# A change to a kernel

A Trainium2 kernel in raw Bass. Each change is traced through the code before it is run; then its result is given, and at the end why.

## The inputs

The reference program's inputs, by name, type and shape:

~~~text
x: float32 [32, 32, 512]
cond_128: float32 [32, 128]
fside_S_0: float32 [32]
L0_cond_weight: float32 [32, 8, 9]
L0_cond_c_weight: float32 [32, 128]
L0_ffn_w_gate: float32 [8, 170, 64]
L0_ffn_w_up: float32 [8, 170, 64]
L0_ffn_w_down: float32 [8, 64, 170]
L1_cond_W0: float32 [128, 128]
L1_cond_b0: float32 [128]
L1_cond_W1: float32 [128, 128]
L1_cond_b1: float32 [128]
L1_cond_W2: float32 [128, 8]
L1_cond_b2: float32 [8]
L1_cond_weight: float32 [8, 32, 32, 1]
L1_cond_bias_k: float32 [8, 32]
L1_ffn_gate_w: float32 [32, 512]
L1_ffn_expert_w: float32 [32, 512, 512]
L1_ffn_expert_b: float32 [32, 512]
~~~

## The kernel

This version passes the check below. Parts that the changes do not touch are left out, as marked.

~~~python
import concourse.bass as bass
from concourse import mybir
from contextlib import ExitStack
F32 = mybir.dt.float32
F32R = mybir.dt.float32r
BF16 = mybir.dt.bfloat16
I32 = mybir.dt.int32
U32 = mybir.dt.uint32
ALU = mybir.AluOpType
ACT = mybir.ActivationFunctionType
AX = mybir.AxisListType
P = 128
NB, CH, D = 32, 32, 512
TOK = NB * CH
NT = TOK // P
NPT = P // CH
R = D // P
TAPS = 9
QW = P + 2
OCT = 8
IN8, HID8, OUT8 = D // OCT, 170, D // OCT
OB = P // OCT
HC = -(-HID8 // OB)
HALF = TOK // 2
TPH = NT // 2
BW = HC * IN8
KC = 8
E = 32
DC = D // P
U = 8
NW = 2 * U
EARLY, MIDDLE = 3, 12
LAG = 5
XU = 2
G0 = E // U - 1
CHUNKS = TOK // P
XMAX = 16
PADROW = 1 << 20
C_ID, C_IO, C_MK, C_TRI, C_THR, C_ONE = 0, 128, 160, 164, 196, 204
CF_W = C_ONE + P
B_UP, B_ONE = 0, P
CB_W = 2 * P
GROUPS = {
    "nets": (("cond", NB), ("cwt", CH), ("w0", P), ("w1", P), ("w2", KC), ("b01", 2), ("rows", CH + KC)),
    "mix": (("perm", OCT * P // 2), ("wrep", CH * KC), ("bkr", KC)),
    "kept": (("cbf", CB_W // 2), ("gwt", DC * E), ("rec", NT * 2 * 4)),
}
NETS, MIX, KEPT = (sum(w for _, w in GROUPS[g]) for g in ("nets", "mix", "kept"))
def split(ap, group):
    out, at = [], 0
    for _, w in GROUPS[group]:
        out.append(ap[:, at:at + w])
        at += w
    return out
def build_adaln_ffn(nc, a):
    ctx = ExitStack()
    with ctx:
        def dram(name, shape, dt):
            return nc.dram_tensor(name, shape, dt, kind="Internal").ap()
# ... lines 60 to 63 left out
        def region(size):
            at = cur[0]
            cur[0] += -(-size // 32) * 32
            assert cur[0] <= nc.sbuf_usable_end, (cur[0], nc.sbuf_usable_end)
            return at
        def put(name, shape, dt, at):
            return nc.alloc_sbuf_tensor_at(name, shape, dt, offset=at)
        def own(name, shape, dt):
            n = 4 if dt != BF16 else 2
            for s in shape[1:]:
                n *= s
            return put(name, shape, dt, region(n))
        class Cursor:
            def __init__(self, at, size):
                self.at, self.end = at, at + size
            def put(self, name, shape, dt):
                n = 4 if dt != BF16 else 2
                for s in shape[1:]:
                    n *= s
                t = put(name, shape, dt, self.at)
                self.at += -(-n // 32) * 32
                assert self.at <= self.end, name
                return t
        MB = R * HC * P * 4
        YB = R * TOK * 4
# ... lines 89 to 106 left out
        su = Cursor(r_h, 2 * HC * HALF * 4)
        xp = su.put("xp", [P, NB, QW], F32)
        base = su.put("base", [P, 3, BW], F32)
        wc = su.put("wc", [P, 3, P], F32)
        nets = su.put("nets", [P, NETS], F32)
        cb = su.put("cb", [P, NB, CH], F32)
# ... lines 113 to 121 left out
        perm, wrep, bkr = split(mix[:], "mix")
        perm = perm.bitcast(BF16).rearrange("p (k o) -> p k o", k=OCT)
        wrep = wrep.rearrange("p (o k) -> p o k", k=KC)
        prod = sw.put("prod", [P, CH, KC], F32)
# ... lines 126 to 164 left out
        before = own("before", [E, XMAX], F32)
        lst = own("lst", [1, 2 * XMAX + 1 + XMAX], F32)
        todo = own("todo", [1, 2 * XMAX + 1], I32)
        bank = [ctx.enter_context(nc.psum_tensor(f"bank{i}", [P, 512], F32)) for i in range(8)]
        CONV = bank[0:2]
        CBB = bank[2:4]
        PG, PU = bank[2:4], bank[5:7]
        PD = (bank[4], bank[7])
        G, UU, DN = bank[0:2], bank[2:4], bank[5:7]
        BY, BT = bank[4], bank[7]
        XT, RS = bank[0:2], bank[2:4]
        def LG(j):
            return DN[0] if j == TPH - 1 else G[0]
        def PS(j):
            return DN[0] if j in (TPH - 2, TPH - 1) else UU[0]
        def sem(name):
            return ctx.enter_context(nc.semaphore(name))
        wc_in, cf_in, nets_in, mix_in, sel_in, kept_in, eb_in, base_in = (
            sem(s) for s in ("wc_in", "cf_in", "nets_in", "mix_in", "sel_in", "kept_in", "eb_in", "base_in"))
        XPG = (0, 1, 2, 4, 8)
        xp_in = [sem(f"xp_in{g}") for g in range(len(XPG) - 1)]
        acc_in = sem("acc_in")
        pads_in = sem("pads_in")
        w_in = [sem(f"w_in{b}") for b in range(NW)]
        dve_chain, act_chain = sem("dve_chain"), sem("act_chain")
        ctx_mm, diag_done, cb_mm, cb_done = (sem(s) for s in ("ctx_mm", "diag_done", "cb_mm", "cb_done"))
        h1_mm, h1_done, h2_mm, h2_done = (sem(s) for s in ("h1_mm", "h1_done", "h2_mm", "h2_done"))
        att_mm, att_max, att_exp, att_done = (sem(s) for s in ("att_mm", "att_max", "att_exp", "att_done"))
        attx_mm, attx_done, mix_done = (sem(s) for s in ("attx_mm", "attx_done", "mix_done"))
        asum_done, scale_mm, tern_done = (sem(s) for s in ("asum_done", "scale_mm", "tern_done"))
        pg_mm, pg_done, pu_mm, pu_done, pd_mm, pd_done = (sem(s) for s in ("pg_mm", "pg_done", "pu_mm", "pu_done", "pd_mm", "pd_done"))
        conv_mm, convt_done, y0hi_done, y0lo_done = (sem(s) for s in ("conv_mm", "convt_done", "y0hi_done", "y0lo_done"))
        g_mm, u_mm, silu_done, h_done, hhi_done, hlo_done = (sem(s) for s in ("g_mm", "u_mm", "silu_done", "h_done", "hhi_done", "hlo_done"))
        d_mm, acc_done = sem("d_mm"), sem("acc_done")
        y_mm, y_done, yt_mm, yt_done, lg_mm = (sem(s) for s in ("y_mm", "y_done", "yt_mm", "yt_done", "lg_mm"))
        y_stored = [sem(f"y_stored{i}") for i in range(2)]
        gap_done, th_done, choice_done, pos_mm, slots_done, combt_done, eb_mm, acc2_done = (
            sem(s) for s in ("gap_done", "th_done", "choice_done", "pos_mm", "slots_done", "combt_done", "eb_mm", "acc2_done"))
        recs_out = sem("recs_out")
        cnt_mm, more_done, incl_mm, before_done, list_mm, todo_done = (
            sem(s) for s in ("cnt_mm", "more_done", "incl_mm", "before_done", "list_mm", "todo_done"))
        rec_in = [sem(f"rec_in{b}") for b in range(U)]
        yg_in = [sem(f"yg_in{b}") for b in range(U)]
        res_out = sem("res_out")
        yg_zero, pool_steps, sp_steps = sem("yg_zero"), sem("pool_steps"), sem("sp_steps")
        xt_mm, xt_done, r_mm, res_done = (sem(s) for s in ("xt_mm", "xt_done", "r_mm", "res_done"))
        out_base = sem("out_base")
        ident = cf[:, C_ID:C_ID + P]
        iota = cf[:, C_IO:C_IO + E]
        bmask = cf[:, C_MK:C_MK + NPT]
        ones = cf[:, C_ONE:C_ONE + P]
        block = ctx.enter_context(nc.Block())
        @block.sync
        def _(sp):
            sp.dma_start(wc[:], a["wc"]).then_inc(wc_in, 16)
            for n, (g0, g1) in enumerate(zip(XPG, XPG[1:])):
                sp.dma_start(xp[:, NPT * g0:NPT * g1], a["xp"][:, NPT * g0:NPT * g1]).then_inc(xp_in[n], 16)
                if n == 0:
                    sp.dma_start(base[:], a["base"]).then_inc(base_in, 16)
            sp.dma_start(sel[:], a["sel"]).then_inc(sel_in, 16)
            sp.dma_start(kept[:], a["kept"]).then_inc(kept_in, 16)
            sp.dma_start(eb[:], a["eb"]).then_inc(eb_in, 16)
            sp.dma_start(acc[:], a["x"].rearrange("(j p) d -> p j d", p=P)).then_inc(acc_in, 16)
            sp.dma_start(slots.rearrange("(c p e) w -> p c (e w)", p=P, e=E),
                         a["pads"].unsqueeze(1).to_broadcast([P, CHUNKS + 1, 4 * E])).then_inc(pads_in, 16)
            def load_w(e, b):
                for h_ in range(2):
                    sp.dma_start(wbuf[b][:, 2 * h_:2 * h_ + 2],
                                 a["w"][bass.ds(e, 1), :, 2 * h_:2 * h_ + 2].rearrange("a p c d -> p (a c) d")).then_inc(w_in[b], 16)
            def load_rec(chunk, e, b):
                sp.dma_start(rect[:, b], slots_v[bass.ds(chunk, 1), :, bass.ds(e, 1), :].rearrange("c p e w -> (c p) (e w)")).then_inc(rec_in[b], 16)
            sp.wait_ge(pd_mm, OCT)
            sp.wait_ge(mix_done, NT)
            for t in range(EARLY):
                load_w(t, t)
            def store_y(j):
                sp.wait_ge(y_done, j + 1)
                sp.dma_start(y_tab[P * j:P * (j + 1)], yv[:, j % 2]).then_inc(y_stored[j % 2], 16)
            def store_base(j):
                sp.wait_ge(acc2_done, j + 1)
                sp.dma_start(a["out"][P * j:P * (j + 1)], acc[:, j]).then_inc(out_base, 16)
            for j in range(NT):
                if j == TPH:
                    sp.wait_ge(u_mm, 2 * HC)
                    sp.wait_ge(g_mm, 2 * HC)
                if j >= TPH:
                    for t in range(EARLY, MIDDLE):
                        if (t - EARLY) * TPH // (MIDDLE - EARLY) == j - TPH:
                            load_w(t, t)
                store_y(j)
# ... lines 255 to 298 left out
        def _(pool):
            for g in range(NT):
                pool.wait_ge(y0hi_done, g + 1)
                nc.gpsimd.tensor_tensor(y0lo[:, :, P * g:P * (g + 1)], convt[:, g % 2], y0hi[:, :, P * g:P * (g + 1)].bitcast(F32), ALU.subtract).then_inc(y0lo_done, 1)
            pool.wait_ge(pads_in, 16)
            pool.wait_ge(kept_in, 16)
            for j in range(NT):
                pool.wait_ge(slots_done, j + 1)
                for k in range(2):
                    pool.indirect_dma_start(out=slots, out_offset=bass.IndirectOffsetOnAxis(ap=sid[:, j, k:k + 1], axis=0),
                                            in_=rec[:, j, k], in_offset=None).then_inc(recs_out, 16)
            pool.wait_ge(d_mm, NT)
            for b in range(U):
                nc.gpsimd.memset(yg[b][:], 0.0).then_inc(yg_zero, 1)
            pool.wait_ge(yg_zero, U)
            for i in range(2):
                pool.wait_ge(y_stored[i], NT // 2 * 16)
            last_token, last_row = pool.to_reg(TOK - 1), pool.to_reg(TOK + P - 1)
            def gather(n, b, used=None):
                pool.wait_ge(rec_in[b], n * 16)
                if used is not None:
                    pool.wait_ge(xt_mm, used)
                pool.sem_inc(pool_steps, 1)
                pool.indirect_dma_start(out=yg[b][:], out_offset=None, in_=y_tab,
                                        in_offset=bass.IndirectOffsetOnAxis(ap=rect[:, b, 0:1].bitcast(U32), axis=0),
                                        bounds_check=last_token, oob_is_err=False).then_inc(yg_in[b], 16)
            def scatter(t, b):
                pool.wait_ge(res_done, t + 1)
                if not (isinstance(t, int) and t == 0):
                    pool.wait_ge(res_out, t * 16)
                pool.sem_inc(pool_steps, 1)
                pool.indirect_dma_start(out=a["out"], out_offset=bass.IndirectOffsetOnAxis(ap=rect[:, b, 1:2].bitcast(U32), axis=0),
                                        in_=res[b][:], in_offset=None, compute_op=ALU.add,
                                        bounds_check=last_row).then_inc(res_out, 16)
            for t in range(U):
                gather(1, t)
                if t == LAG:
                    pool.wait_ge(out_base, 16 * (NT + 1))
                if t >= LAG:
                    scatter(t - LAG, t - LAG)
            with pool.Fori(0, G0) as g:
                for u in range(U):
                    gather(g + 2, u, g * U + (u + 1))
                    scatter(g * U + (U + u - LAG), (u - LAG) % U)
            for u in range(XU):
                gather(G0 + 2, u, E + u - U + 1)
                scatter(E + u - LAG, (u - LAG) % U)
            for t in range(E + XU - LAG, E + XU):
                scatter(t, t % U)
            pool.wait_ge(todo_done, 1)
            bodies = pool.value_load(todo[0:1, 2 * XMAX:2 * XMAX + 1], min_val=0, max_val=XMAX // XU - 1)
            with pool.If(bodies > 0):
                with pool.Fori(1, bodies + 1) as g:
                    for u in range(XU):
                        gather(g + (G0 + 2), u, g * XU + (E + u - XU + 1))
                    for u in range(XU):
                        scatter(g * XU + (E + u), u)
        @block.scalar
        def _(act):
            chain = [0]
            def link(ins):
                chain[0] += 1
                ins.then_inc(act_chain, 1)
                act.wait_ge(act_chain, chain[0])
            act.dma_start(nets[:], a["nets"]).then_inc(nets_in, 16)
            act.dma_start(cf[:], a["cf"]).then_inc(cf_in, 16)
            act.dma_start(mix[:], a["mix"]).then_inc(mix_in, 16)
            act.wait_ge(base_in, 16)
            for m in range(3):
                if m:
                    act.wait_ge(asum_done, m)
                nc.scalar.activation(low[:], base[:, m], ACT.Abs, accum_out=asum[:, m:m + 1]).then_inc(asum_done, 1)
            for hm, bcol, h, hd in ((h1_mm, 0, h1, h1_done), (h2_mm, 1, h2, h2_done)):
                act.wait_ge(hm, 1)
                nc.scalar.activation(h[:], BY[:, NB * bcol:NB * (bcol + 1)], ACT.Gelu, bias=b01[:, bcol:bcol + 1]).then_inc(hd, 1)
                if bcol == 0:
                    act.wait_ge(cb_mm, 1)
                    for h_ in range(2):
                        nc.scalar.activation(cb[:].rearrange("p n c -> p (n c)")[:, 512 * h_:512 * (h_ + 1)], CBB[h_][:], ACT.Copy).then_inc(cb_done, 1)
            def conv_hi(g):
                act.wait_ge(convt_done, g + 1)
                nc.scalar.activation(y0hi[:, :, P * g:P * (g + 1)], convt[:, g % 2], ACT.Copy).then_inc(y0hi_done, 1)
            def gate_table(k):
                act.wait_ge(pg_mm, k + 1)
                for h_ in range(2):
                    v = nc.scalar.activation(mg[:, 2 * h_:2 * h_ + 2, :, OB * k:OB * (k + 1)],
                                             PG[h_][:, 0:BW // 2].rearrange("p (r c o) -> p r c o", r=2, o=OB), ACT.Copy)
                v.then_inc(pg_done, 1)
            def down_table(k):
                act.wait_ge(pd_mm, k + 1)
                for h_, (c0, c1) in enumerate(((0, 6), (6, HC))):
                    v = nc.scalar.activation(md[:, c0:c1, OUT8 * k:OUT8 * (k + 1)],
                                             PD[h_][:, 0:(c1 - c0) * OUT8].rearrange("p (c o) -> p c o", o=OUT8), ACT.Copy)
                v.then_inc(pd_done, 1)
            conv_hi(0)
            for g in range(NT):
                gate_table(g)
                if g == 0:
                    conv_hi(1)
                if g + 2 < NT:
                    conv_hi(g + 2)
                if g == 1:
                    act.wait_ge(att_max, 1)
                    nc.scalar.activation(att[:], BY[0:NB, 64:64 + KC], ACT.Exp, bias=sm[:, 1:2], accum_out=sm[:, 2:3]).then_inc(att_exp, 1)
                if g == 4:
                    act.wait_ge(attx_mm, 1)
                    nc.scalar.activation(attx[:].rearrange("p g k -> p (g k)"), BT[:, 64:64 + NT * KC], ACT.Copy).then_inc(attx_done, 1)
            def silu(n):
                act.wait_ge(g_mm, n + 1)
                if n >= 2:
                    act.wait_ge(h_done, n - 1)
                nc.scalar.activation(stmp[:, n % 2], G[n % 2][:], ACT.Silu, scale=wsc[:, 0:1]).then_inc(silu_done, 1)
            def hid_hi(n):
                act.wait_ge(h_done, n + 1)
                nc.scalar.activation(hhi[:, n % HC], htmp[:, n % 2], ACT.Copy).then_inc(hhi_done, 1)
            def y_evac(j):
                act.wait_ge(y_mm, j + 1)
                if j == 0:
                    act.wait_ge(y0lo_done, NT)
                if j >= 2:
                    act.wait_ge(y_stored[j % 2], j // 2 * 16)
                    act.wait_ge(yt_mm, j - 1)
                nc.scalar.activation(yv[:, j % 2], BY[:], ACT.Identity, bias=aggb[:, j:j + 1]).then_inc(y_done, 1)
            def yt_evac(j):
                act.wait_ge(yt_mm, j + 1)
                if j >= 1:
                    act.wait_ge(lg_mm, j)
                nc.scalar.activation(yT[:].rearrange("p c t -> p (c t)"), BT[:], ACT.Copy).then_inc(yt_done, 1)
            def weight_tanh(j):
                act.wait_ge(gap_done, j + 1)
                nc.scalar.activation(th[:], gap[:], ACT.Tanh, scale=0.5).then_inc(th_done, 1)
            act.wait_ge(tern_done, 3)
            for half in range(2):
                for c in range(HC):
                    n = half * HC + c
                    silu(n)
                    if c >= 1:
                        hid_hi(n - 1)
                    if half == 0 and 1 <= c <= OCT:
                        down_table(c - 1)
                    if half == 1:
                        if c == 0:
                            y_evac(TPH - 1)
                        if c == 3:
                            yt_evac(TPH - 1)
                        if c == 6:
                            weight_tanh(TPH - 1)
                hid_hi(half * HC + HC - 1)
                for t in range(1, TPH):
                    j = half * TPH + t
                    y_evac(j - 1)
                    if t >= 2:
                        weight_tanh(j - 2)
                    yt_evac(j - 1)
                if half == 0:
                    weight_tanh(TPH - 2)
            y_evac(NT - 1)
            weight_tanh(NT - 2)
            yt_evac(NT - 1)
            weight_tanh(NT - 1)
            def evac(t, n, b, scattered=None):
                act.wait_ge(rec_in[b], n * 16)
                act.wait_ge(r_mm, t + 1)
                if scattered is not None:
                    act.wait_ge(res_out, scattered)
                nc.scalar.activation(res[b][:], RS[b % 2][:], ACT.Copy, scale=rect[:, b, 2:3].bitcast(F32)).then_inc(res_done, 1)
            for t in range(U):
                evac(t, 1, t)
            with act.Fori(0, G0) as g:
                for u in range(U):
                    evac(g * U + (U + u), g + 2, u, g * (16 * U) + 16 * (u + 1))
            for u in range(XU):
                evac(E + u, G0 + 2, u, 16 * (E + u - U + 1))
            act.wait_ge(todo_done, 1)
            bodies = act.value_load(todo[0:1, 2 * XMAX:2 * XMAX + 1], min_val=0, max_val=XMAX // XU - 1)
            with act.If(bodies > 0):
                with act.Fori(1, bodies + 1) as g:
# ... lines 476 to 478 left out
        def _(dve):
            chain = [0]
            def link(ins):
                chain[0] += 1
                ins.then_inc(dve_chain, 1)
                dve.wait_ge(dve_chain, chain[0])
# ... lines 485 to 488 left out
            dve.wait_ge(scale_mm, 1)
            nc.vector.tensor_scalar(wsc[:], BT[:, 32:35], 1.0 / (OCT * HID8 * IN8), None, ALU.mult).then_inc(dve_chain, 1)
            chain[0] += 1
            dve.wait_ge(dve_chain, chain[0])
            nc.vector.tensor_scalar(thr[:], wsc[:], 0.5, None, ALU.mult).then_inc(dve_chain, 1)
            nc.vector.tensor_scalar(nthr[:], wsc[:], -0.5, None, ALU.mult).then_inc(dve_chain, 1)
            nc.vector.tensor_tensor(sud[:], wsc[:, 1:2], wsc[:, 2:3], ALU.mult).then_inc(dve_chain, 1)
            chain[0] += 3
            dve.wait_ge(dve_chain, chain[0])
            def quantize(m):
                link(nc.vector.tensor_scalar(low[:], base[:, m], nthr[:, m:m + 1], None, ALU.is_lt))
                nc.vector.scalar_tensor_tensor(tern[:, m], base[:, m], thr[:, m:m + 1], low[:], ALU.is_gt, ALU.subtract).then_inc(tern_done, 1)
                dve.wait_ge(tern_done, m + 1)
            def conv_evac(g):
                dve.wait_ge(conv_mm, g + 1)
                if g == 0:
                    dve.wait_ge(cb_done, 2)
                if g >= 2:
                    dve.wait_ge(y0hi_done, g - 1)
                    dve.wait_ge(y0lo_done, g - 1)
                nc.vector.tensor_tensor(convt[:, g % 2].rearrange("p r (n c) -> p r n c", c=CH),
                                        CONV[g % 2][:].rearrange("p (n r c) -> p r n c", n=NPT, c=CH),
                                        cb[:, NPT * g:NPT * (g + 1)].unsqueeze(1).to_broadcast([P, R, NPT, CH]), ALU.add).then_inc(convt_done, 1)
            def up_table(k):
                dve.wait_ge(pu_mm, k + 1)
                for h_ in range(2):
                    v = nc.vector.tensor_copy(mu[:, 2 * h_:2 * h_ + 2, :, OB * k:OB * (k + 1)],
                                              PU[h_][:, 0:BW // 2].rearrange("p (r c o) -> p r c o", r=2, o=OB))
                v.then_inc(pu_done, 1)
            def mixed_kernel(t):
                link(nc.vector.tensor_tensor(prod[:], wrep, attx[:, t].unsqueeze(1).to_broadcast([P, CH, KC]), ALU.mult))
                link(nc.vector.tensor_reduce(aggt[:], prod[:], AX.X, ALU.add))
                nc.vector.tensor_tensor(bd[:, t].rearrange("p (b o) -> p b o", b=NPT),
                                        aggt[:].unsqueeze(1).to_broadcast([P, NPT, CH]),
                                        bmask.unsqueeze(2).to_broadcast([P, NPT, CH]), ALU.mult).then_inc(mix_done, 1)
                dve.wait_ge(mix_done, t + 1)
            quantize(0)
            conv_evac(0)
            quantize(1)
            conv_evac(1)
            for g in range(NT):
                up_table(g)
                if g + 2 < NT:
                    conv_evac(g + 2)
                if g == 0:
                    quantize(2)
                if g == 1:
                    dve.wait_ge(att_mm, 1)
                    link(nc.vector.reduce_max(sm[:, 0:1], BY[0:NB, 64:64 + KC], axis=AX.X))
                    nc.vector.tensor_scalar(sm[:, 1:2], sm[:, 0:1], -1.0, None, ALU.mult).then_inc(att_max, 1)
                if g == 2:
                    dve.wait_ge(att_exp, 1)
                    link(nc.vector.reciprocal(sm[:, 3:4], sm[:, 2:3]))
                    nc.vector.tensor_scalar(att[:], att[:], sm[:, 3:4], None, ALU.mult).then_inc(att_done, 1)
                if g == NT - 1:
                    dve.wait_ge(attx_done, 1)
                    dve.wait_ge(mix_in, 16)
                    link(nc.vector.tensor_tensor(prod[:, 0:NT, :], attx[:], bkr.unsqueeze(1).to_broadcast([P, NT, KC]), ALU.mult))
                    link(nc.vector.tensor_reduce(aggb[:], prod[:, 0:NT, :], AX.X, ALU.add))
            def hidden(n):
                dve.wait_ge(silu_done, n + 1)
                dve.wait_ge(u_mm, n + 1)
                if n >= 2:
                    dve.wait_ge(hhi_done, n - 1)
                    dve.wait_ge(hlo_done, n - 1)
                nc.vector.tensor_tensor(htmp[:, n % 2], UU[n % 2][:], stmp[:, n % 2], ALU.mult).then_inc(h_done, 1)
            def hid_lo(n):
                dve.wait_ge(hhi_done, n + 1)
                nc.vector.tensor_tensor(hlo[:, n % HC], htmp[:, n % 2], hhi[:, n % HC].bitcast(F32), ALU.subtract).then_inc(hlo_done, 1)
            def acc_evac(j):
                if j == 0:
                    dve.wait_ge(acc_in, 16)
                dve.wait_ge(d_mm, j + 1)
                nc.vector.scalar_tensor_tensor(acc[:, j], DN[j % 2][:], sud[:, 0:1], acc[:, j], ALU.mult, ALU.add).then_inc(acc_done, 1)
            def choose(j):
                dve.wait_ge(lg_mm, j + 1)
                link(nc.vector.max(mx[:], LG(j)[:, 0:E]))
                nc.vector.tensor_tensor(gap[:], mx[:, 0:1], mx[:, 1:2], ALU.subtract).then_inc(gap_done, 1)
                link(nc.vector.max_index(ix[:], mx[:], LG(j)[:, 0:E]))
                for k in range(2):
                    link(nc.vector.tensor_scalar(oh[:, k], iota, ix[:, k:k + 1], None, ALU.is_equal))
                link(nc.vector.tensor_tensor(amat[:, j], oh[:, 0], oh[:, 1], ALU.add))
            def weigh(j):
                dve.wait_ge(th_done, j + 1)
                for k, s in ((0, 0.5), (1, -0.5)):
                    link(nc.vector.tensor_scalar(rec[:, j, k, 2:3].bitcast(F32), th[:], s, 0.5, ALU.mult, ALU.add))
                link(nc.vector.tensor_scalar(comb[:], oh[:, 0], rec[:, j, 0, 2:3].bitcast(F32), None, ALU.mult))
                nc.vector.scalar_tensor_tensor(comb[:], oh[:, 1], rec[:, j, 1, 2:3].bitcast(F32), comb[:], ALU.mult, ALU.add).then_inc(choice_done, 1)
            def place(j):
                dve.wait_ge(pos_mm, j + 1)
                nc.vector.tensor_copy(combT[:], PS(j)[0:E, 64:64 + P]).then_inc(combt_done, 1)
                link(nc.vector.scalar_tensor_tensor(lg[:], PS(j)[:, E:2 * E], float(E), iota, ALU.mult, ALU.add))
                for k in range(2):
                    link(nc.vector.scalar_tensor_tensor(junk[:], iota, ix[:, k:k + 1], lg[:], ALU.is_equal, ALU.mult, accum_out=sidf[:, k:k + 1]))
                nc.vector.tensor_copy(sid[:, j], sidf[:]).then_inc(slots_done, 1)
                dve.wait_ge(slots_done, j + 1)
            def add_bias(j):
                dve.wait_ge(eb_mm, j + 1)
                nc.vector.tensor_tensor(acc[:, j], acc[:, j], BT[:], ALU.add).then_inc(acc2_done, 1)
            dve.wait_ge(kept_in, 16)
            for half in range(2):
                for c in range(HC):
                    n = half * HC + c
                    hidden(n)
                    if c >= 1:
                        hid_lo(n - 1)
                    if half == 0 and 1 <= c <= NT:
                        mixed_kernel(c - 1)
                    if half == 1:
                        if c == 2:
                            place(TPH - 2)
# ... lines 600 to 607 left out
                        if c == 10:
                            add_bias(TPH - 1)
                hid_lo(half * HC + HC - 1)
                for t in range(TPH):
                    j = half * TPH + t
                    if t >= 2:
                        choose(j - 2)
# ... lines 615 to 617 left out
                    acc_evac(j)
                if half == 0:
                    choose(TPH - 2)
                    weigh(TPH - 2)
# ... lines 622 to 629 left out
            def xt_evac(i, u, first=False):
                dve.wait_ge(xt_mm, i + 1)
                if not first:
                    dve.wait_ge(r_mm, i - 1)
                nc.vector.tensor_copy(xT[u % 2][:].rearrange("p c t -> p (c t)"), XT[u % 2][:]).then_inc(xt_done, 1)
            xt_evac(0, 0, True)
            xt_evac(1, 1, True)
            dve.wait_ge(cnt_mm, 1)
            link(nc.vector.tensor_copy(cnt[:], BY[0:E, 0:1]))
            nc.vector.tensor_scalar(junk[0:E, 0:8], cf[0:E, C_THR:C_THR + 8], cnt[:, 0:1], 0.0, ALU.is_lt, ALU.add, accum_out=more[:]).then_inc(more_done, 1)
            dve.wait_ge(incl_mm, 1)
            link(nc.vector.tensor_copy(incl[:], BY[0:E, 0:1]))
            nc.vector.tensor_scalar(before[:], iota[0:E, 0:XMAX], incl[:, 0:1], None, ALU.is_ge).then_inc(before_done, 1)
            dve.wait_ge(list_mm, 1)
            ends = lst[:, 2 * XMAX + 1:]
            link(nc.vector.tensor_copy(lst[:, 0:2 * XMAX + 1], BY[0:1, 0:2 * XMAX + 1]))
            link(nc.vector.tensor_scalar(ends, lst[:, 0:XMAX], float(E), None, ALU.is_ge))
            link(nc.vector.tensor_tensor(lst[:, 0:XMAX], lst[:, 0:XMAX], ends, ALU.subtract))
            link(nc.vector.scalar_tensor_tensor(lst[:, XMAX:2 * XMAX], iota[0:1, 0:XMAX], 1.0, lst[:, XMAX:2 * XMAX], ALU.add, ALU.subtract))
            link(nc.vector.scalar_tensor_tensor(junk[0:1, 0:XMAX], ends, float(CHUNKS), lst[:, XMAX:2 * XMAX], ALU.mult, ALU.max))
            link(nc.vector.tensor_copy(lst[:, XMAX:2 * XMAX], junk[0:1, 0:XMAX]))
            link(nc.vector.tensor_scalar(junk[0:1, 0:XMAX // XU - 1], cf[0:1, C_IO + XU:C_IO + XMAX:XU], lst[:, 2 * XMAX:2 * XMAX + 1], 0.0, ALU.is_lt, ALU.add,
                                         accum_out=lg[0:1, 0:1]))
            nc.vector.tensor_copy(todo[:, 2 * XMAX:2 * XMAX + 1], lg[0:1, 0:1]).then_inc(dve_chain, 1)
            chain[0] += 1
            link(nc.vector.tensor_copy(todo[:, 0:2 * XMAX], lst[:, 0:2 * XMAX]))
            nc.vector.engine_nop().then_inc(todo_done, 1)
            for t in range(2, U):
                xt_evac(t, t)
            with dve.Fori(0, G0) as g:
                for u in range(U):
                    xt_evac(g * U + (U + u), u)
            for u in range(XU):
                xt_evac(E + u, u)
            bodies = dve.value_load(todo[0:1, 2 * XMAX:2 * XMAX + 1], min_val=0, max_val=XMAX // XU - 1)
            with dve.If(bodies > 0):
                with dve.Fori(1, bodies + 1) as g:
                    for u in range(XU):
                        xt_evac(g * XU + (E + u), u)
        @block.tensor
        def _(pe):
            mm = nc.tensor.matmul
            def conv(g):
                if g in XPG:
                    pe.wait_ge(xp_in[XPG.index(g)], 16)
                if g >= 2:
                    pe.wait_ge(convt_done, g - 1)
                for b in range(NPT):
                    for s in range(3):
                        v = mm(CONV[g % 2][:, P * b:P * (b + 1)], xp[:, NPT * g + b, s:s + P], wc[:, s], start=(s == 0), stop=(s == 2))
                v.then_inc(conv_mm, 1)
            def table(k, m, banks, made, used):
                if k >= 1:
                    pe.wait_ge(used, k)
                cut = BW // 2 if m < 2 else 6 * OUT8
                for h_, (c0, c1) in enumerate(((0, cut), (cut, BW))):
                    v = mm(banks[h_][:, 0:c1 - c0], perm[:, k], tern[:, m, c0:c1], start=True, stop=True)
                v.then_inc(made, 1)
            pe.wait_ge(wc_in, 16)
            conv(0)
            pe.wait_ge(nets_in, 16)
            pe.wait_ge(cf_in, 16)
            mm(BT[0:NB, 0:CH], cond, cwt, start=True, stop=False)
            mm(BT[0:NB, 0:CH], ones[0:1, 0:NB], rows[0:1, 0:CH], start=False, stop=True).then_inc(ctx_mm, 1)
            mm(BY[:, 0:NB], w0s, cond, start=True, stop=True).then_inc(h1_mm, 1)
            conv(1)
            pe.wait_ge(diag_done, 1)
            pe.wait_ge(asum_done, 3)
            mm(BT[:, 32:35], ones, asum[:], start=True, stop=True).then_inc(scale_mm, 1)
            for h_ in range(2):
                v = mm(CBB[h_][:], ones[0:NB, :], diag[:].rearrange("b n c -> b (n c)")[:, 512 * h_:512 * (h_ + 1)], start=True, stop=True)
            v.then_inc(cb_mm, 1)
            pe.wait_ge(h1_done, 1)
            mm(BY[:, NB:2 * NB], w1s, h1[:], start=True, stop=True).then_inc(h2_mm, 1)
            pe.wait_ge(cb_done, 2)
            pe.wait_ge(mix_in, 16)
            for g in range(NT):
                if g == 0:
                    pe.wait_ge(tern_done, 1)
                table(g, 0, PG, pg_mm, pg_done)
                if g + 2 < NT:
                    conv(g + 2)
                if g == 0:
                    pe.wait_ge(tern_done, 2)
                table(g, 1, PU, pu_mm, pu_done)
                if g == 0:
                    pe.wait_ge(h2_done, 1)
                    mm(BY[0:NB, 64:64 + KC], h2[:], w2s, start=True, stop=False)
                    mm(BY[0:NB, 64:64 + KC], ones[0:1, 0:NB], rows[0:1, CH:CH + KC], start=False, stop=True).then_inc(att_mm, 1)
                if g == 3:
                    pe.wait_ge(sel_in, 16)
                    pe.wait_ge(att_done, 1)
                    for t in range(NT):
                        v = mm(BT[:, 64 + KC * t:64 + KC * (t + 1)], sel[:, t], att[:], start=True, stop=True)
                    v.then_inc(attx_mm, 1)
            pe.wait_ge(pg_done, OCT)
            pe.wait_ge(pu_done, OCT)
            def hidden(n, half):
                c = n % HC
                if n % HC == 0:
                    pe.wait_ge(y0hi_done, (half + 1) * TPH)
                    pe.wait_ge(y0lo_done, (half + 1) * TPH)
                for banks, tab, used, made in ((G, mg, silu_done, g_mm), (UU, mu, h_done, u_mm)):
                    if n >= 2:
                        pe.wait_ge(used, n - 1)
                    for r in range(R):
                        for part, y in enumerate((y0hi, y0lo)):
                            v = mm(banks[n % 2][:], tab[:, r, c], y[:, r, HALF * half:HALF * (half + 1)],
                                   start=(r == 0 and part == 0), stop=(r == R - 1 and part == 1))
                    v.then_inc(made, 1)
            issued = {"yt": 0, "bias": 0}
            def y(j):
                pe.wait_ge(acc_done, j + 1)
                if j >= 1:
                    pe.wait_ge(y_done, j)
                mm(BY[:], bd[:, j], acc[:, j], start=True, stop=True).then_inc(y_mm, 1)
            def bank_read():
                if issued["yt"]:
                    pe.wait_ge(yt_done, issued["yt"])
                if issued["bias"]:
                    pe.wait_ge(acc2_done, issued["bias"])
            def yt(j):
                pe.wait_ge(y_done, j + 1)
                bank_read()
                for c in range(DC):
                    v = nc.tensor.transpose(BT[:, P * c:P * (c + 1)], yv[:, j % 2, P * c:P * (c + 1)], ident)
                v.then_inc(yt_mm, 1)
                issued["yt"] += 1
            def logits(j):
                pe.wait_ge(yt_done, j + 1)
                if j >= 1:
                    pe.wait_ge(choice_done, j)
                if j == TPH - 1:
                    pe.wait_ge(slots_done, j)
                for c in range(DC):
                    v = mm(LG(j)[:, 0:E], yT[:, c], gwt[:, c], start=(c == 0), stop=(c == DC - 1))
                v.then_inc(lg_mm, 1)
            def positions(j):
                pe.wait_ge(choice_done, j + 1)
                if j >= 1:
                    pe.wait_ge(slots_done, j)
                for t in range(j):
                    mm(PS(j)[:, E:2 * E], cbf[:, B_ONE:B_ONE + P], amat[:, t], start=(t == 0), stop=False)
                mm(PS(j)[:, E:2 * E], cbf[:, B_UP:B_UP + P], amat[:, j], start=(j == 0), stop=True)
                nc.tensor.transpose(PS(j)[0:E, 64:64 + P], comb[:], ident).then_inc(pos_mm, 1)
            def bias(j):
                pe.wait_ge(combt_done, j + 1)
                if j == 0:
                    pe.wait_ge(eb_in, 16)
                bank_read()
                mm(BT[:], combT[:], eb[:], start=True, stop=True).then_inc(eb_mm, 1)
                issued["bias"] += 1
            L = TPH - 1
            beside_hidden = {0: (y, L), 1: (positions, L - 1), 2: (yt, L), 3: (bias, L - 1), 4: (logits, L), 7: (positions, L), 9: (bias, L)}
            def beside_down(j):
                t = j % TPH
                return {**({1: (y, j - 1), 4: (yt, j - 1), 8: (logits, j - 1)} if t >= 1 else {}),
                        **({6: (positions, j - 2), 10: (bias, j - 2)} if t >= 2 else {})}
            def down(j):
                half, t = divmod(j, TPH)
                if j >= 2:
                    pe.wait_ge(acc_done, j - 1)
# ... lines 792 to 794 left out
                for c in range(HC):
                    if t == 0:
                        pe.wait_ge(hhi_done, half * HC + c + 1)
                        pe.wait_ge(hlo_done, half * HC + c + 1)
                    for part, h in enumerate((hhi, hlo)):
                        v = mm(DN[j % 2][:], h[:, c, P * t:P * (t + 1)], md[:, c], start=(c == 0 and part == 0), stop=(c == HC - 1 and part == 1))
                    if c == HC - 1:
                        v.then_inc(d_mm, 1)
                    if c in steps:
                        step, tile = steps[c]
                        step(tile)
            for half in range(2):
                for c in range(HC):
                    if half == 1 and c == 1:
                        pe.wait_ge(choice_done, TPH - 1)
                    hidden(half * HC + c, half)
                    if half == 0 and c < OCT:
                        if c == 0:
                            pe.wait_ge(attx_done, 1)
                            pe.wait_ge(tern_done, 3)
                        table(c, 2, PD, pd_mm, pd_done)
                    if half == 1 and c in beside_hidden:
                        step, tile = beside_hidden[c]
                        step(tile)
                pe.wait_ge(pd_done, OCT)
                for t in range(TPH):
                    down(half * TPH + t)
            y(NT - 1)
            positions(NT - 2)
# ... lines 824 to 828 left out
            def transposes(t, n, b, first=False):
                pe.wait_ge(yg_in[b], n * 16)
                if not first:
                    pe.wait_ge(xt_done, t - 1)
                for c in range(DC):
                    v = nc.tensor.transpose(XT[b % 2][:, P * c:P * (c + 1)], yg[b][:, P * c:P * (c + 1)], ident)
                v.then_inc(xt_mm, 1)
            def product(t, n, b, first=False):
                pe.wait_ge(xt_done, t + 1)
                pe.wait_ge(w_in[b], n * 32)
                if not first:
                    pe.wait_ge(res_done, t - 1)
                for c in range(DC):
                    v = mm(RS[b % 2][:], xT[b % 2][:, c], wbuf[b][:, c], start=(c == 0), stop=(c == DC - 1))
                v.then_inc(r_mm, 1)
            transposes(0, 1, 0, True)
            for j in range(NT):
                v = mm(BY[0:E, 0:1], amat[:, j], cbf[:, B_ONE:B_ONE + 1], start=(j == 0), stop=(j == NT - 1))
            v.then_inc(cnt_mm, 1)
            transposes(1, 1, 1, True)
            product(0, 1, 0, True)
            pe.wait_ge(more_done, 1)
            mm(BY[0:E, 0:1], cf[0:E, C_TRI:C_TRI + E], more[:], start=True, stop=True).then_inc(incl_mm, 1)
            pe.wait_ge(before_done, 1)
            mm(BY[0:1, 0:XMAX], ones[0:E, 0:1], before[:], start=True, stop=True)
            mm(BY[0:1, XMAX:2 * XMAX], more[:], before[:], start=True, stop=True)
            mm(BY[0:1, 2 * XMAX:2 * XMAX + 1], more[:], ones[0:E, 0:1], start=True, stop=True).then_inc(list_mm, 1)
            for t in range(2, U):
                transposes(t, 1, t)
# ... lines 858 to 860 left out
            with pe.Fori(0, G0) as g:
                for u in range(U):
                    if u < U - 1:
                        transposes(g * U + (U + u + 1), g + 2, u + 1)
                    else:
                        transposes(g * U + (2 * U), g + 3, 0)
                    product(g * U + (U + u), g + 1, U + u)
# ... lines 868 to 879 left out
def layouts(i):
# ... lines 881 to 883 left out
    out = {}
    xp = np.zeros((R, CH, NB, QW), f)
    xp[:, :, :, 1:1 + P] = x.reshape(NB, CH, P, R).transpose(3, 1, 0, 2)
    out["xp"] = xp.reshape(P, NB, QW)
    out["x"] = x.reshape(TOK, D)
    cw = i["L0_cond_weight"]
    per = CH // 4
    wc = np.zeros((R, CH, 3, R, CH), f)
    for s in range(R):
        for d in range(3):
            for r in range(R):
                tap = 4 * (d - 1) + s - r + 4
                if 0 <= tap < TAPS:
                    for co in range(CH):
                        g0 = co // per * per
                        wc[s, g0:g0 + per, d, r, co] = cw[co, :, tap]
    out["wc"] = wc.reshape(P, 3, P)
    def hidden_pad(w, axis):
        shape = list(w.shape)
        shape[axis] = HC * OB
        p = np.zeros(shape, f)
        p[tuple(slice(0, n) for n in w.shape)] = w
        return p
    base = np.zeros((P, 3, BW), f)
    for m, k in enumerate(("L0_ffn_w_gate", "L0_ffn_w_up")):
        w = hidden_pad(i[k], 1).reshape(OCT, HC * OB, OB, R)
        base[:, m] = w.transpose(0, 2, 3, 1).reshape(P, BW)
    w = hidden_pad(i["L0_ffn_w_down"], 2).reshape(OCT, OUT8, HC, OB)
    base[:, 2] = w.transpose(0, 3, 2, 1).reshape(P, BW)
    out["base"] = base
# ... lines 914 to 918 left out
    o["wrep"] = np.tile(i["L1_cond_weight"][..., 0].transpose(2, 1, 0), (NPT, 1, 1))
    o["bkr"] = np.tile(i["L1_cond_bias_k"].T, (NPT, 1))
# ... lines 921 to 923 left out
    def bf16_bits(v):
        return (np.ascontiguousarray(v).view(np.uint32) >> 16).astype(np.uint16).reshape(P, -1).view(f)
    sel = np.zeros((NB, NT, P), f)
    for b in range(NB):
        sel[b, b // NPT, b % NPT * CH:(b % NPT + 1) * CH] = 1
    out["sel"] = sel
    S = np.zeros((OCT, OCT, OCT), f)
    S[0, 0, 0] = 1
    for n in range(1, OCT):
        S[0, n, n] = S[n, 0, n] = 1
        S[n, n, 0] = -1
    for t in ((1, 2, 3), (1, 4, 5), (1, 7, 6), (2, 4, 6), (2, 5, 7), (3, 4, 7), (3, 6, 5)):
        for v in range(3):
            p_, q_, r_ = t[v], t[(v + 1) % 3], t[(v + 2) % 3]
            S[p_, q_, r_], S[q_, p_, r_] = 1, -1
    perm = np.zeros((OCT, OB, OCT, OCT, OB), f)
    for j in range(OCT):
        for n in range(OCT):
            for k in range(OCT):
                for d in range(OB):
                    perm[j, d, k, n, d] = S[j, n, k]
    o["perm"] = bf16_bits(perm.reshape(P, OCT, P))
    cf = np.zeros((P, CF_W), f)
    cf[:, C_ID:C_ID + P] = np.eye(P)
    cf[:, C_IO:C_IO + E] = np.arange(E)
    cf[:, C_MK:C_MK + NPT] = np.arange(P)[:, None] // CH == np.arange(NPT)
    cf[0:E, C_TRI:C_TRI + E] = np.triu(np.ones((E, E)))
    cf[:, C_THR:C_THR + 8] = np.append(np.arange(1, CHUNKS) * P, 2 * TOK)
# ... lines 952 to 966 left out
    out["pads"] = pads.reshape(P, E * 4)
    return {k: np.ascontiguousarray(v) for k, v in out.items()}
def kernel(**inputs):
    import numpy as np
    import concourse.bacc as bacc
    from concourse.bass_utils import run_bass_kernel_spmd
    arrays = layouts({k: np.asarray(v) for k, v in inputs.items()})
    nc = bacc.Bacc("TRN2", target_bir_lowering=False, num_devices=1)
    a = {k: nc.dram_tensor(f"in_{k}", v.shape, mybir.dt.from_np(v.dtype), kind="ExternalInput").ap() for k, v in arrays.items()}
    a["out"] = nc.dram_tensor("out", (TOK + P, D), F32, kind="ExternalOutput").ap()
    build_adaln_ffn(nc, a)
    r = run_bass_kernel_spmd(nc, [{f"in_{k}": v for k, v in arrays.items()}], core_ids=[0])
    return r.results[0]["out"][0:TOK].reshape(NB, CH, D)
~~~

## The check

Each version is built for the chip and then run in the instruction-level simulator with its race detector on. The run must end, and the outputs must be finite and agree with the reference within bounds. A version can fail by a data race, a semaphore race, a deadlock, NaN or inf, wrong values, a read of memory that it has not written, or a refusal by the build. The simulator fills memory that was never written with NaN and refuses most reads of bytes that still belong to an earlier tile.

## Change 1, to the kernel above

~~~diff
--- before.py
+++ after.py
@@ -214,6 +214,12 @@
         bmask = cf[:, C_MK:C_MK + NPT]
         ones = cf[:, C_ONE:C_ONE + P]
         block = ctx.enter_context(nc.Block())
+        TABLES = 2 * OCT
+        BATCHES = [(g, b) for g in range(2, NT) for b in range(NPT)]
+        def batches_by(i):
+            return min(len(BATCHES), (i + 1) * len(BATCHES) // (TABLES - 1))
+        CONV_BESIDE = {i // 2: BATCHES[batches_by(i) - 1][0] if BATCHES[batches_by(i) - 1][1] == NPT - 1 else BATCHES[batches_by(i) - 1][0] - 1
+                       for i in range(TABLES) if batches_by(i) // NPT > batches_by(i - 1) // NPT}
         @block.sync
         def _(sp):
             sp.dma_start(wc[:], a["wc"]).then_inc(wc_in, 16)
@@ -395,8 +401,8 @@
                 gate_table(g)
                 if g == 0:
                     conv_hi(1)
-                if g + 2 < NT:
-                    conv_hi(g + 2)
+                if g in CONV_BESIDE:
+                    conv_hi(CONV_BESIDE[g])
                 if g == 1:
                     act.wait_ge(att_max, 1)
                     nc.scalar.activation(att[:], BY[0:NB, 64:64 + KC], ACT.Exp, bias=sm[:, 1:2], accum_out=sm[:, 2:3]).then_inc(att_exp, 1)
@@ -431,11 +437,11 @@
             for half in range(2):
                 for c in range(HC):
                     n = half * HC + c
+                    if half == 0 and 1 <= c <= OCT:
+                        down_table(c - 1)
                     silu(n)
                     if c >= 1:
                         hid_hi(n - 1)
-                    if half == 0 and 1 <= c <= OCT:
-                        down_table(c - 1)
                     if half == 1:
                         if c == 0:
                             y_evac(TPH - 1)
@@ -528,8 +534,8 @@
             conv_evac(1)
             for g in range(NT):
                 up_table(g)
-                if g + 2 < NT:
-                    conv_evac(g + 2)
+                if g in CONV_BESIDE:
+                    conv_evac(CONV_BESIDE[g])
                 if g == 0:
                     quantize(2)
                 if g == 1:
@@ -669,15 +675,15 @@
         @block.tensor
         def _(pe):
             mm = nc.tensor.matmul
-            def conv(g):
-                if g in XPG:
+            def conv(g, b):
+                if b == 0 and g in XPG:
                     pe.wait_ge(xp_in[XPG.index(g)], 16)
-                if g >= 2:
+                if b == 0 and g >= 2:
                     pe.wait_ge(convt_done, g - 1)
-                for b in range(NPT):
-                    for s in range(3):
-                        v = mm(CONV[g % 2][:, P * b:P * (b + 1)], xp[:, NPT * g + b, s:s + P], wc[:, s], start=(s == 0), stop=(s == 2))
-                v.then_inc(conv_mm, 1)
+                for s in range(3):
+                    v = mm(CONV[g % 2][:, P * b:P * (b + 1)], xp[:, NPT * g + b, s:s + P], wc[:, s], start=(s == 0), stop=(s == 2))
+                if b == NPT - 1:
+                    v.then_inc(conv_mm, 1)
             def table(k, m, banks, made, used):
                 if k >= 1:
                     pe.wait_ge(used, k)
@@ -686,13 +692,15 @@
                     v = mm(banks[h_][:, 0:c1 - c0], perm[:, k], tern[:, m, c0:c1], start=True, stop=True)
                 v.then_inc(made, 1)
             pe.wait_ge(wc_in, 16)
-            conv(0)
+            for b in range(NPT):
+                conv(0, b)
             pe.wait_ge(nets_in, 16)
             pe.wait_ge(cf_in, 16)
             mm(BT[0:NB, 0:CH], cond, cwt, start=True, stop=False)
             mm(BT[0:NB, 0:CH], ones[0:1, 0:NB], rows[0:1, 0:CH], start=False, stop=True).then_inc(ctx_mm, 1)
             mm(BY[:, 0:NB], w0s, cond, start=True, stop=True).then_inc(h1_mm, 1)
-            conv(1)
+            for b in range(NPT):
+                conv(1, b)
             pe.wait_ge(diag_done, 1)
             pe.wait_ge(asum_done, 3)
             mm(BT[:, 32:35], ones, asum[:], start=True, stop=True).then_inc(scale_mm, 1)
@@ -703,15 +711,13 @@
             mm(BY[:, NB:2 * NB], w1s, h1[:], start=True, stop=True).then_inc(h2_mm, 1)
             pe.wait_ge(cb_done, 2)
             pe.wait_ge(mix_in, 16)
-            for g in range(NT):
-                if g == 0:
-                    pe.wait_ge(tern_done, 1)
-                table(g, 0, PG, pg_mm, pg_done)
-                if g + 2 < NT:
-                    conv(g + 2)
-                if g == 0:
-                    pe.wait_ge(tern_done, 2)
-                table(g, 1, PU, pu_mm, pu_done)
+            for g in range(OCT):
+                for m, banks, made, used in ((0, PG, pg_mm, pg_done), (1, PU, pu_mm, pu_done)):
+                    if g == 0:
+                        pe.wait_ge(tern_done, m + 1)
+                    table(g, m, banks, made, used)
+                    for tile, b in BATCHES[batches_by(2 * g + m - 1):batches_by(2 * g + m)]:
+                        conv(tile, b)
                 if g == 0:
                     pe.wait_ge(h2_done, 1)
                     mm(BY[0:NB, 64:64 + KC], h2[:], w2s, start=True, stop=False)
@@ -722,6 +728,7 @@
                     for t in range(NT):
                         v = mm(BT[:, 64 + KC * t:64 + KC * (t + 1)], sel[:, t], att[:], start=True, stop=True)
                     v.then_inc(attx_mm, 1)
+            pe.wait_ge(convt_done, NT)
             pe.wait_ge(pg_done, OCT)
             pe.wait_ge(pu_done, OCT)
             def hidden(n, half):
~~~

### Trace

1. Hunks in order.
- Top: adds TABLES, BATCHES, batches_by and CONV_BESIDE (host integers).
- ACT table loop: `conv_hi(g + 2)` becomes `conv_hi(CONV_BESIDE[g])` (convt, y0hi, y0hi_done).
- ACT hidden loop: `down_table(c - 1)` moves ahead of `silu(n)` (banks 4 and 7, md, pd_done).
- DVE table loop: `conv_evac` is keyed by CONV_BESIDE (banks 0 and 1, convt, convt_done).
- PE `conv(g, b)`: one batch per call, waits at b == 0, increment at b == 3.
- PE start: conv(0, ·) and conv(1, ·) as loops of four.
- PE table loop: batches are spread after 16 tables.
- PE end: new `pe.wait_ge(convt_done, NT)`.

2. Schedule numbers. TOK = 1024, NT = 8, NPT = 4, TABLES = 16. BATCHES has 6 * 4 = 24 entries. batches_by(i) = min(24, (i+1)*24//15). For i = -1..15 this gives 0, 1, 3, 4, 6, 8, 9, 11, 12, 14, 16, 17, 19, 20, 22, 24, 24. The slices adjoin, so each batch is issued exactly once, and the last slice is empty.

3. CONV_BESIDE. batches_by // 4 rises at i = 2, 4, 7, 9, 12, 14. The last batches there are entries 3, 7, 11, 15, 19, 23, all with b == 3, so the first arm applies. The dict is {1:2, 2:3, 3:4, 4:5, 6:6, 7:7}. No key collides, and tiles 2 to 7 each appear once and in order. The counts g+1 in conv_evac and conv_hi therefore still match their semaphores.

4. Could DVE wait for a tile that PE issues only behind a table needing DVE? Per trip:
- g = 0: DVE does only up_table(0) and quantize(2). PE issues (2,0) after `convt_done` ≥ 1, met by conv_evac(0) ahead of the loop, then (2,1) and (2,2).
- g = 1: table(1,0) needs pg_done 1; (2,3) makes conv_mm 3. Table(1,1) needs pu_done 1, then (3,0) needs convt_done 2 from conv_evac(1), ahead of the loop. DVE's up_table(1) then conv_evac(2) needs conv_mm 3, already issued, and y0hi/y0lo 1.
- g = 2: (3,2),(3,3) make conv_mm 4; after table(2,1), (4,0) needs convt_done 3 from DVE trip 1. That trip needs nothing later from PE.
- g = 3: (4,1),(4,2), table(3,1), (4,3) makes conv_mm 5. Then att_done, from DVE trip 2, after conv_evac(3) with conv_mm 4 and y0hi_done 2 (conv_hi(1), ACT trip 0).

5. Later trips.
- g = 4: table(4,0) needs pg_done 4; ACT reaches gate_table(3) after conv_hi(3), which needs convt_done 4 from DVE trip 2. (5,0) also needs convt_done 4. Table(4,1) needs pu_done 4, which up_table(3) gives before conv_evac(4). (5,3) makes conv_mm 6.
- g = 5: (6,0) needs convt_done 5, from DVE trip 3 with conv_mm 5. No evacuation is keyed here.
- g = 6: (6,3) makes conv_mm 7 after table(6,0), whose pg_done 6 follows ACT's conv_hi(5), fed by conv_evac(5) in DVE trip 4. (7,0) needs convt_done 6, the same evacuation.
- g = 7: (7,3) makes conv_mm 8 before table(7,1), which needs pu_done 7. DVE's up_table(7) then conv_evac(7) needs y0hi_done 6, given by conv_hi(5).

Every awaited increment comes earlier in the combined order, so no cycle forms.

6. ACT exp and attx. Trip 1's exp waits att_max from DVE trip 1, after conv_evac(2); conv_hi(2) ahead of it needs the same evacuation. Trip 4's attx copy waits attx_mm, issued in PE trip 3. ACT conv_hi(5) just before it needs conv_mm 6, issued in PE trip 4 behind pg_done 4 and pu_done 4 only. Both are reachable.

7. Is bank reuse between split batches safe? Tile g writes bank g % 2 only after convt_done g-1, hence after tile g-2 was read. The wait sits at b == 0 and batches b = 1..3 follow on the same queue. Tile 3 in bank 1 runs while tile 2 in bank 0 is read, and tables use banks 2, 3, 5, 6. DVE reads bank g % 2 only after conv_mm g+1, attached to the b == 3 matmul. The Trainium skill's TensorE page says matmuls start and complete in program order, so earlier batches have landed.

8. Accumulation bits: every batch opens with start at s == 0, which clears written-bits over the whole bank. Each batch finishes its three taps inside one call, so no open group shares the bank; cleared bits leave data intact, as the PSUM page states. Interleaved tables touch other banks.

9. xp loads: `if b == 0 and g in XPG` gives waits at tiles 0, 1, 2, 4 on xp_in 0..3. Tile 3 belongs to the [2,4) group and tiles 5 to 7 to [4,8). All reads are covered.

10. What did the old order guarantee that has gone? Formerly conv_evac(7) preceded up_table(6), so pu_done 8 implied that banks 0 and 1 were read. Now conv_evac(7) follows up_table(7), while hidden(0) and hidden(1) write G = bank[0:2] with no silu wait. The added `pe.wait_ge(convt_done, NT)` requires all eight evacuations. UU on banks 2 and 3 is covered by pg_done 8.

11. SBUF overlay: xp, base and cb lie in the r_h area, sized like hhi and hlo. ACT's first hhi write waits h_done 1. That follows DVE's hidden(0), behind conv_evac(7)'s cb read, and u_mm 1, behind all convolution matmuls on PE. It therefore still starts after the last reads.

12. convt reuse: conv_evac(g) waits y0hi_done and y0lo_done g-1, both readers of tile g-2. y0hi and y0lo for half 0 are gated on 4 and for half 1 on 8 in `hidden`. conv_hi(7) still runs before ACT's silu loop.

13. Does the moved down_table deadlock? At c = 1, down_table(0) waits pd_mm 1, from table(0,2) after hidden(0), which needs nothing from silu. At c = 3, down_table(2) waits pd_mm 3, behind PE hidden(2) needing silu_done 1 and h_done 1, and pd_done 2. All exist: silu(0) and silu(1) are issued, as is down_table(1). At c = 8, down_table(7) needs hidden(7), hence silu_done 6 and h_done 6. DVE hidden(5) needs hhi_done 4, given by hid_hi(3) at c = 4. It closes with margin.

14. Moved md write: down_table(0) loses the h_done 1 wait that preceded it through hid_hi(0). The md placement is left out. DVE work formerly covered only by that wait is the aggb step and conv_evac(7). Their inputs and scratch (prod, attx, mix) stay in use by mixed_kernel and table(·,2) during the down tables. The convt write and cb read by conv_evac(7) are ordered through convt_done before hidden(0). No printed line shows a new overlap.

15. Forecast. No fault was found. The riskiest access is PE's write of banks 0 and 1 in hidden(0) and hidden(1) against DVE's later conv_evac(6) and conv_evac(7); `pe.wait_ge(convt_done, NT)` closes it. The residual doubt is the unseen SBUF placement. The version is expected to pass.

Verdict before the run: it passes the check (chance of passing: 91 in 100).

### Result

The version passed the check.

## Why change 1 passed

A near version failed with a data race:

~~~text
PsumBankConflict: PSUM bank conflict (core 0): PE WRITE(bank1) and the earlier DVE READ(bank1) both use PSUM bank 1, partitions 0-31, and nothing orders them: the earlier instruction is DVE instruction #39 and engine PE is only synchronized with DVE instructions through #38.
Prior Instruction I-1503 : DVE TensorTensor wait:S[y0lo_done]>=6 out=[dt.float32@convt_76_set+512:[[1024, 128], [1, 512]]] in=[dt.float32@bank1_set:[[512, 128], [32, 4], [128, 4], [1, 32]], dt.float32@cb_65_set+896:[[1024, 128], [0, 4], [1, 128]]] op=AluOpType.add  update:S[convt_done]++1
[cut]
~~~

From that version to this one:

~~~diff
--- before.py
+++ after.py
@@ -729,4 +729,5 @@
                         v = mm(BT[:, 64 + KC * t:64 + KC * (t + 1)], sel[:, t], att[:], start=True, stop=True)
                     v.then_inc(attx_mm, 1)
+            pe.wait_ge(convt_done, NT)
             pe.wait_ge(pg_done, OCT)
             pe.wait_ge(pu_done, OCT)
~~~

The place most easily broken is the bank hand-over from convolution to hidden layer. `CONV_BESIDE` ends `6: 6, 7: 7`, so DVE runs `up_table(7)` and then `conv_evac(7)`, which reads `CONV[1]`, bank 1. PE's `hidden(1, 0)` writes `G[1]`, also bank 1. With n < 2 it skips the `silu_done` wait, and the half-0 waits made ahead of it, in `hidden(0, 0)`, stop at `y0hi_done` and `y0lo_done` 4.

In the kernel before the change, `conv_evac(7)` ran in trip 5, ahead of `up_table(7)`, so `pe.wait_ge(pu_done, OCT)` covered it. In the new order `pu_done` 8 comes one DVE instruction too early. `pe.wait_ge(convt_done, NT)` counts that last evacuation.

The near version differs by that line alone. Its message names I-1503 with `y0lo_done` >= 6, `cb` offset 896 and `convt` offset 512, which is tile 7. It is DVE #39, while PE is synchronized only through #38, likely the second copy of `up_table(7)`. The writer is likely `hidden(1, 0)`.

The deciding rule is the skill's PSUM page: two engines may not use one bank and quadrant at once. The code supplies the order, and the message confirms it was missing. The near version was not run on a chip.

The trace in hindsight. Step 10 decided it: the moved evacuation, the lost cover from `pu_done`, and the wait that replaces it.
Step 6 is false in "behind pg_done 4 and pu_done 4 only": `conv(5, 0)` in the same PE trip also waits `convt_done` 4, and trip 3 waited `att_done`. No cycle results.
Step 14 is false in "formerly covered only by that wait" for `conv_evac(7)`: ACT's `conv_hi(7)` already waited `convt_done` 8. It also leaves out DVE's `hidden(0)`, which `down_table(0)` followed only through that `h_done` 1 wait.
Step 15 is too wide: `conv_evac(6)` precedes `up_table(7)`, so `pu_done` 8 orders it, and the new wait is needed only for tile 7, bank 1.
Steps 11 and 14 rested on left-out SBUF placement; the pass settles that doubt for the simulator.

To carry over. When work is respaced across a loop, find which instruction now comes last on the reading engine and check that the next writer of its PSUM bank is ordered after that instruction, for example by a wait on its own semaphore or on a later compute instruction of its engine, since a neighbour's count may have covered it only through the old order.
